# A change to a kernel

A Trainium2 kernel in raw Bass. Each change is traced through the code before it is run; then its result is given, and at the end why.

## The inputs

The reference program's inputs, by name, type and shape:

~~~text
x: float32 [6250, 128]
src: int32 [206250]
dst: int32 [206250]
edge_attr_128: float32 [206250, 128]
L0_gnn_W_w: float32 [128, 128]
L0_gnn_W_b: float32 [128]
L0_gnn_a_w: float32 [256, 1]
L0_gnn_a_b: float32 [1]
L1_gnn_ln_gamma: float32 [128]
L1_gnn_ln_beta: float32 [128]
L1_gnn_phi_w1: float32 [128, 128]
L1_gnn_phi_b1: float32 [128]
L1_gnn_phi_w2: float32 [128, 128]
L1_gnn_phi_b2: float32 [128]
L1_gnn_theta_w: float32 [128, 128]
L1_gnn_theta_b: float32 [128]
L2_gnn_Wl: float32 [128, 128]
L2_gnn_bl: float32 [128]
L2_gnn_Wr: float32 [128, 128]
L2_gnn_br: float32 [128]
L3_gnn_W: float32 [128, 128]
L3_gnn_att_src: float32 [1, 4, 32]
L3_gnn_att_dst: float32 [1, 4, 32]
L3_gnn_bias: float32 [128]
~~~

## The kernel

This version passes the check below. Parts that the changes do not touch are left out, as marked.

~~~python
import concourse.bass as bass
from concourse import mybir
from contextlib import ExitStack
F32 = mybir.dt.float32
I32 = mybir.dt.int32
BF16 = mybir.dt.bfloat16
ALU = mybir.AluOpType
ACT = mybir.ActivationFunctionType
AX = mybir.AxisListType
ENG = mybir.EngineType
P = 128
N, E, D = 6250, 206250, 128
# ... lines 13 to 17 left out
HALF = 16
PAIRS = HALF // 2
# ... lines 20 to 26 left out
W = 132
ROW = D + W
NPX = NTX // 2
QC = NPX // P
# ... lines 31 to 58 left out
        self.taken.append(self.nc.alloc_semaphore(fresh("sem")))
# ... lines 60 to 64 left out
    def __init__(self, eng, sem, start=0):
        self.eng, self.sem, self.n, self.start = eng, sem, 0, start
# ... lines 67 to 71 left out
    def __init__(self, eng, sem, passed, start=0):
# ... lines 73 to 77 left out
def bc(ap, shape):
    return ap.broadcast_to(shape)
def flat(ap):
    return ap.rearrange("p a b -> p (a b)")
def gnn_kernel(nc, ins, out):
# ... lines 83 to 104 left out
    with es:
# ... lines 106 to 118 left out
        with nc.sbuf_tensor([1, NPX], I32) as runs, nc.sbuf_tensor([1, 1], I32) as unsorted:
            with nc.sbuf_tensor([P, 3, ET], I32) as ends:
# ... lines 121 to 123 left out
        with nc.sbuf_tensor([P, NB, W], F32) as agg:
# ... lines 125 to 127 left out
        with nc.sbuf_tensor([P, NB, 3, D], BF16) as tab3, nc.sbuf_tensor([P, NPX], F32) as keep:
            l1_nodes(nc, c, ins, qtab[0:1, :], table1, tab3, keep, loc_by_src)
            l1_edges(nc, c, ins, blk_a, table1, rows, tab3, keep, loc_by_src, running)
        with nc.sbuf_tensor([P, NB, W], F32) as agg:
            c["agg"] = agg
            l1_finish(nc, c, ins, table1, running, last_pairs)
            with nc.sbuf_tensor([P, 2, NJ], BF16) as ends_of, nc.sbuf_tensor([1, NJ], I32) as dst_blk, nc.sbuf_tensor([1, NJ // IG], I32) as src_blk:
                l2_lists(nc, c, qtab, tile_rows, starts, meet_rows, ends_of, dst_blk, src_blk)
                with nc.sbuf_tensor([P, NB, 3, XW], BF16) as parts:
# ... lines 137 to 139 left out
        with nc.sbuf_tensor([P, NB, 2 * HEADS], F32) as seg:
            with nc.sbuf_tensor([P, NTX], F32) as final, nc.sbuf_tensor([P, NPX], F32) as fence, nc.sbuf_tensor([P, NPX, HEADS], F32) as adst:
# ... lines 142 to 146 left out
def constants_phase(nc, ins, c):
    x_sb, ident = c["x"], c["ident"]
    with nc.semaphore() as made, nc.semaphore() as loaded, nc.semaphore() as pool_chain, nc.Block() as block:
# ... lines 150 to 178 left out
def rank_phase(nc, c, ins, ends, blk_a, blk_b, last_pairs, last_pairs_b, runs, unsorted, rows, listed, by_loc, no_by_loc, ordered, qtab):
    es = ExitStack()
    sb = lambda shape, dt=F32: es.enter_context(nc.sbuf_tensor(fresh("buf"), shape, dt))
    sem = PhaseSemaphores(nc)
    es.callback(sem.give_back)
    G, BY_ACT = HALF // 2, NBLK // 2
    ones = c["ones"]
    with es:
        src, dst, after = (ends[:, k, :] for k in range(3))
# ... lines 188 to 205 left out
        padded, pads, dve_chain, pool_chain, counted, prefixed, keyed, sided = (sem() for _ in range(8))
# ... lines 207 to 210 left out
        with nc.Block() as block:
            @block.sync
            def _(sp):
                sp.wait_ge(pads, 1)
                slots = rows.rearrange("(p t) c -> p t c", p=P)
                def fill_pairs(which, count):
                    at = nc.values_load_multi_w_load_instructions(
                        fill[0:1, which], engines=[ENG.SP], min_val=0, max_val=NTR // 2 - 1,
                        skip_runtime_bounds_check_because="a pair to be filled that is not one of the NPX is given its own spare pair where it is made")[1]
# ... lines 220 to 223 left out
                fill_pairs(slice(NFILL // PAIRS * PAIRS, NFILL), NFILL % PAIRS)
# ... lines 225 to 431 left out
            def _(dve):
                ch = Chain(dve, dve_chain)
# ... lines 434 to 448 left out
                def count_sources(n):
# ... lines 450 to 452 left out
                    with dve.Fori(0, (NBLK - BY_ACT) // STEP) as i:
                        lp = Chain(dve, dve_chain, start=i + n)
# ... lines 455 to 461 left out
                    ch = Chain(dve, dve_chain, start=n)
# ... lines 463 to 465 left out
                def count_targets(n):
                    dve.wait_ge(sided, BY_ACT + 1 + NBLK)
                    ch = Chain(dve, dve_chain, start=n)
# ... lines 469 to 471 left out
                def place_blocks(k, n):
                    dve.sem_inc(counted, 1)
                    dve.wait_ge(prefixed, k + 1)
                    ch = Chain(dve, dve_chain, start=n)
# ... lines 476 to 482 left out
                    ch.link(nc.vector.tensor_tensor(reached[:], bc(qno[:].unsqueeze(2), [P, QC, NB]), bc(cum[:, 0:NB].unsqueeze(1), [P, QC, NB]), ALU.is_ge))
# ... lines 484 to 493 left out
                ch = Chain(dve, dve_chain, start=n)
# ... lines 495 to 505 left out
                with dve.Fori(0, NBLK // 2) as i:
                    lp = Chain(dve, dve_chain, start=i * 4 + n)
# ... lines 508 to 516 left out
                ch = Chain(dve, dve_chain, start=n)
# ... lines 518 to 534 left out
                ch = Chain(dve, dve_chain, start=n)
                find_last(ch, 1)
                ch.link(nc.vector.tensor_tensor(reached[:], reached[:], bc(gain[:, 0:NB].unsqueeze(1), [P, QC, NB]), ALU.mult))
# ... lines 538 to 549 left out
def spread_phase(nc, ins, c, blk_b, runs, unsorted, rows, listed, ordered, qtab, lists, loc_rows, fences):
    es = ExitStack()
    sb = lambda shape, dt=F32: es.enter_context(nc.sbuf_tensor(fresh("buf"), shape, dt))
    sem = PhaseSemaphores(nc)
    es.callback(sem.give_back)
    tab, R = c["tab"], 4
    WT = D + 2
    assert NH % R == 0 and R * HALF <= 2 * NB
    with es:
        st, rec, at = sb([P, R, HALF, ROW]), sb([P, R, HALF, 4], I32), sb([P, R, HALF], I32)
        oh, ohT = sb([P, 2, HALF, P]), sb([P, 2, 4 * P])
# ... lines 561 to 565 left out
        loaded, consts, dve_chain, based, hot, turned, ohT_ready, expanded, evacuated, placed, gathering, kept = (sem() for _ in range(12))
# ... lines 567 to 571 left out
        with nc.Block() as block:
# ... lines 573 to 648 left out
            def _(pe):
# ... lines 650 to 652 left out
                with pe.Fori(0, NH // R) as i:
                    for h in range(R):
# ... lines 655 to 664 left out
                        for g in range(4):
                            pe.wait_ge(ohT_ready, 4 * n + (g + 1))
                            turn_onehot(nc, c, oh[:, h % 2], psT, g).then_inc(turned, 1)
# ... lines 668 to 686 left out
            def _(dve):
                ch = Chain(dve, dve_chain)
# ... lines 689 to 692 left out
                both = lambda b: bc(b[:, 0:NPAIR].unsqueeze(2), [P, NPAIR, 2])
                ch.link(nc.vector.tensor_tensor(far[:], both(shift), bc(slot[:].unsqueeze(1), [P, NPAIR, 2]), ALU.is_gt))
# ... lines 695 to 698 left out
                with dve.Fori(0, NH // R) as i:
                    for h in range(R):
                        n = R * i + h
                        lp = Chain(dve, dve_chain, start=n * DV + n0)
# ... lines 703 to 713 left out
                        onehot(nc, c, oh[:, h % 2], i * (R * HALF) + h * HALF).then_inc(hot, 1)
# ... lines 715 to 734 left out
def load_order_by_dst(nc, qtab, lists, idx, loc, final, fence):
    with (nc.sbuf_tensor([P, NPX], I32) as pair_blk, nc.semaphore() as loaded, nc.semaphore() as dve_chain, nc.Block() as block):
# ... lines 737 to 744 left out
        def _(dve):
            ch = Chain(dve, dve_chain)
# ... lines 747 to 784 left out
def product_tensor(nc, pe, m, ident, ready, blocks, weights):
    for g in range(len(GROUPS) + 1):
# ... lines 787 to 795 left out
        if g:
# ... lines 797 to 800 left out
            for t in range(count):
                for k in range(m.terms):
                    last = nc.tensor.matmul(m.psO[:, b, t * P:(t + 1) * P], m.hT[:, b, k, t * P:(t + 1) * P], weights[k], start=(k == 0), stop=(k == m.terms - 1))
# ... lines 804 to 818 left out
def l0_nodes(nc, c, ins, a_src, a_parts, ends):
    es = ExitStack()
    sb = lambda shape, dt=F32: es.enter_context(nc.sbuf_tensor(fresh("buf"), shape, dt))
    sem = lambda: es.enter_context(nc.semaphore(fresh("sem")))
    tab = c["tab"]
    with es:
# ... lines 825 to 827 left out
        loaded, stats, staged, dve_chain = (sem() for _ in range(4))
        emptied, ends_in = sem(), sem()
        with nc.Block() as block:
# ... lines 831 to 861 left out
            def _(dve):
                ch = Chain(dve, dve_chain)
# ... lines 864 to 870 left out
                product_vector(nc, dve, m, lambda g, first, count, ps: nc.vector.tensor_tensor(
                    tab[:, first:first + count, 0:D], ps, bc(wb[:].unsqueeze(1), [P, count, D]), ALU.add))
                dve.wait_ge(m.consumed, len(GROUPS))
                nc.vector.memset(tab[:, :, D:D + 1], 1.0)
                ch.link(nc.vector.tensor_tensor(tmp[:], tab[:, :, 0:D], bc(aw[:, 0:1], [P, NB, D]), ALU.mult))
                ch.link(nc.vector.tensor_reduce(a_src[:], tmp[:], AX.X, ALU.add))
                ch.link(nc.vector.tensor_tensor(tmp[:], tab[:, :, 0:D], bc(aw[:, 1:2], [P, NB, D]), ALU.mult))
# ... lines 878 to 885 left out
def compared(nc, c, oh, locs, count):
    return nc.vector.tensor_tensor(oh, bc(c["iota"][:].unsqueeze(1), [P, count, P]), bc(locs.unsqueeze(2), [P, count, P]), ALU.is_equal)
def onehot(nc, c, oh, tile0):
    for t in range(HALF):
        last = nc.vector.tensor_scalar(oh[:, t, :], c["iota"][:], c["loc"][:, bass.ds(tile0 + t, 1)], None, ALU.is_equal)
# ... lines 891 to 894 left out
def pair_blocks(nc, engine, blk, i, h, ahead=0, R=2):
# ... lines 896 to 898 left out
def sum_pairs(nc, ps, oh, rows, width):
    for q in range(PAIRS):
        for s in range(2):
            last = nc.tensor.matmul(ps[:, q // 3, (q % 3) * W:(q % 3) * W + width], oh[:, 2 * q + s, :], rows[:, 2 * q + s, 0:width],
                                    start=(s == 0), stop=(s == 1))
    return last
def add_pairs(nc, dve, agg, ps, blocks, width, added, i, h, R=2):
    for q in range(PAIRS):
        dve.wait_ge(added, i * (R * PAIRS) + (h * PAIRS + q + 1))
        a = flat(agg[:, bass.ds(blocks[q], 1), 0:width])
        nc.vector.tensor_tensor(a, a, ps[:, q // 3, (q % 3) * W:(q % 3) * W + width], ALU.add).then_inc(added, 1)
def turn_onehot(nc, c, oh, psT, sg):
    for t in range(4):
        last = nc.tensor.transpose(psT[:, sg % 2, t * P:(t + 1) * P], oh[:, 4 * sg + t, :], c["ident"][:])
    return last
def l0_edges(nc, c, ins, blk, a_parts, stored):
    es = ExitStack()
    sb = lambda shape, dt=F32: es.enter_context(nc.sbuf_tensor(fresh("buf"), shape, dt))
    sem = PhaseSemaphores(nc)
    es.callback(sem.give_back)
    agg, R, U = c["agg"], 3, 2 * HALF
    NU, TURN = NT // U, 8
    GROUPS_U = U // TURN
    assert NU % R == 0 and NT + 2 * U <= NTX and GROUPS_U == 4
    with es:
        rows, oh = sb([P, R, U, W]), sb([P, U, P])
        sel, turned_sel = sb([P, 2, U, P], BF16), sb([P, GROUPS_U, TURN, P], BF16)
        iota, ident = sb([P, P], BF16), sb([P, P], BF16)
        ab, e1, e2, p = sb([P, 1]), sb([P, 2, U]), sb([P, 2, U]), sb([P, 2, U])
        mx, m1, mrun, mold, negm, fac = sb([P, 1]), sb([1, 1]), sb([1, 1]), sb([P, 1]), sb([P, 1]), sb([P, 2])
        psA = es.enter_context(nc.psum_tensor(fresh("psum"), [P, 2, 3, 512], F32))
        psT = es.enter_context(nc.psum_tensor(fresh("psum"), [P, TURN, P], BF16))
        psS_ = es.enter_context(nc.psum_tensor(fresh("psum"), [P, 512], F32))
# ... lines 932 to 938 stand in the diff
        def blocks_of(engine, first_pair):
            return nc.values_load_multi_w_load_instructions(
                blk[0:1, bass.ds(first_pair, PAIRS)], engines=[engine], min_val=0, max_val=NB - 1,
                skip_runtime_bounds_check_because=BLOCK_RANGE)[1]
        with nc.Block() as block:
            @block.sync
            def _(sp):
                sp.dma_start(ab[:], row_of(ins["L0_gnn_a_b"]).broadcast_to([P, 1])).then_inc(loaded, 16)
                sp.wait_ge(loaded, 16)
                for s in range(R):
# ... lines 949 to 951 left out
                with sp.Fori(0, NU // R) as i:
                    for u in range(R):
                        for half in range(2):
                            sp.wait_ge(summed, 2 * R * i + (2 * u + half + 1))
# ... lines 956 to 961 left out
            def _(act):
# ... lines 963 to 965 left out
                def exponents(n, k):
                    act.wait_ge(newmax, n + 1)
                    nc.scalar.activation(p[:, k, :], e2[:, k, :], ACT.Exp, bias=negm[:])
                    nc.scalar.activation(fac[:, k:k + 1], mold[:], ACT.Exp, bias=negm[:]).then_inc(weights, 1)
# ... lines 970 to 974 left out
                with act.Fori(0, NU // (2 * R)) as i:
                    for u in range(2 * R):
                        n = 2 * R * i + u
                        act.wait_ge(added, i * (4 * R * PAIRS) + (2 * u * PAIRS + 1))
                        act.wait_ge(weights, n + 1)
                        nc.scalar.activation(flat(agg[:]), flat(agg[:]), ACT.Copy, scale=fac[:, u % 2:u % 2 + 1]).then_inc(scaled, 1)
                        act.wait_ge(got[u % R], 64 * i + 32 * (u // R) + 32)
                        for half in range(2):
                            tiles, of = bass.ds(i * (2 * R * U) + (2 * u + half) * HALF, HALF), slice(half * HALF, (half + 1) * HALF)
                            nc.scalar.copy(c["loc"][:, tiles].unsqueeze(2), rows[:, u % R, of, W - 2:W - 1])
                            nc.scalar.copy(c["idx"][:, tiles].unsqueeze(2), rows[:, u % R, of, W - 1:W].bitcast(I32)).then_inc(saved, 1)
# ... lines 986 to 991 left out
            def _(pe):
                def turn(m, k, g):
                    pe.wait_ge(hot, 2 * m + (g // 2 + 1))
                    pe.wait_ge(evacuated, 4 * m + g)
                    for t in range(TURN):
                        last = nc.tensor.transpose(psT[:, t, :], sel[:, k, TURN * g + t, :], ident[:])
# ... lines 998 to 1008 left out
                def spread_out(n):
                    pe.wait_ge(max_run, n + 1)
                    nc.tensor.matmul(spread_max, c["ones"][0:1, :], mrun[:], start=True, stop=True).then_inc(max_spread, 1)
                def total(n, s, half, pairs):
                    if pairs[0] == 0:
                        pe.wait_ge(weighted, 2 * n + (half + 1))
                    else:
                        pe.wait_ge(newmax, n + 2)
                    for q in pairs:
                        for k in range(2):
                            t = half * HALF + 2 * q + k
                            last = nc.tensor.matmul(psA[:, half, q // 3, (q % 3) * W:(q % 3) * W + D + 1], oh[:, t, :], rows[:, s, t, 0:D + 1],
# ... lines 1021 to 1034 stand in the diff
                    if whole:
                        total(n, s, 1, range(PAIRS // 2, PAIRS))
                    turn(n + 2, k, 2)
                    score(n + 2, 1, blocks)
                    blocks = blocks_of(ENG.PE, first_pair + PAIRS)
                    turn(n + 2, k, 3)
                    score(n + 2, 2, blocks)
                    score(n + 2, 3, blocks)
                pe.wait_ge(numbered, 1)
                step(-2, 0, 0, 0, whole=False)
                turn_max(0)
                spread_out(0)
                step(-1, 1, 0, 2 * PAIRS, whole=False)
                with pe.Fori(0, NU // (2 * R)) as i:
                    for u in range(2 * R):
                        step(2 * R * i + u, u % 2, u % R, i * (4 * R * PAIRS) + (2 * u + 4) * PAIRS)
            @block.vector
            def _(dve):
                def compare(half, k, s, rows_at, weighed=None):
                    if half == 0:
                        dve.wait_ge(got[s], rows_at)
                    if weighed is not None:
                        dve.wait_ge(weighted, 2 * weighed + (half + 1))
                    of = slice(half * HALF, (half + 1) * HALF)
                    nc.vector.tensor_tensor(sel[:, k, of, :], bc(iota[:].unsqueeze(1), [P, HALF, P]), bc(rows[:, s, of, W - 2:W - 1], [P, HALF, P]),
                                            ALU.is_equal).then_inc(hot, 1)
                def finalize(n, k, s):
                    lp = Chain(dve, dve_chain, start=n * DV)
# ... lines 1063 to 1067 left out
                    nc.vector.tensor_reduce(mx[:], e2[:, k, :], AX.X, ALU.max).then_inc(maxed, 1)
                def raise_max(n):
                    lp = Chain(dve, dve_chain, start=n * DV + 3)
                    dve.wait_ge(max_turned, n + 1)
                    lp.link(nc.vector.tensor_reduce(m1[:], highest, AX.X, ALU.max))
                    nc.vector.tensor_tensor(mrun[:], mrun[:], m1[:], ALU.max).then_inc(max_run, 1)
                def renew(n, again=True):
                    dve.wait_ge(max_spread, n + 1)
                    if again:
                        dve.wait_ge(weights, n)
# ... lines 1078 to 1095 stand in the diff
                nc.vector.memset(c["idx"][:, NT:NTX], DUMMY)
                nc.vector.memset(c["loc"][:, NT:NTX], -1.0)
                nc.vector.tensor_copy(iota[:], c["iota"][:])
                nc.vector.tensor_copy(ident[:], c["ident"][:]).then_inc(numbered, 1)
                nc.vector.memset(mrun[:], NEG)
                nc.vector.memset(negm[:], -NEG).then_inc(cleared, 1)
                nc.vector.memset(agg[:], 0.0).then_inc(added, 1)
                dve.wait_ge(loaded, 16)
                dve.wait_ge(cleared, 1)
                dve.wait_ge(numbered, 1)
                compare(0, 0, 0, 32)
                compare(1, 0, 0, 32)
                finalize(0, 0, 0)
                raise_max(0)
                renew(0, again=False)
                compare(0, 1, 1, 32)
                compare(1, 1, 1, 32)
                finalize(1, 1, 1)
                with dve.Fori(0, NU // (2 * R)) as i:
# ... lines 1115 to 1125 stand in the diff
    agg, x = c["agg"], c["x"]
    es = ExitStack()
    sb = lambda shape, dt=F32: es.enter_context(nc.sbuf_tensor(fresh("buf"), shape, dt))
    sem = lambda: es.enter_context(nc.semaphore(fresh("sem")))
    with es:
        z, zi = sb([P, 1]), sb([P, 1])
        ps = es.enter_context(nc.psum_tensor(fresh("psum"), [P, 512], F32))
        dve_chain, zed, total = sem(), sem(), sem()
        with nc.Block() as block:
            @block.tensor
            def _(pe):
                pe.wait_ge(zed, 1)
                nc.tensor.matmul(ps[:, 0:1], c["ones"][:], z[:], start=True, stop=True).then_inc(total, 1)
            @block.vector
            def _(dve):
                ch = Chain(dve, dve_chain)
                nc.vector.tensor_reduce(z[:], agg[:, :, D:D + 1], AX.XY, ALU.add).then_inc(zed, 1)
                dve.wait_ge(total, 1)
                ch.link(nc.vector.reciprocal(zi[:], ps[:, 0:1]))
                ch.link(nc.vector.scalar_tensor_tensor(x[:], agg[:, :, 0:D], zi[:], x[:], ALU.mult, ALU.add))
def store_phase(nc, x_sb, out):
    with nc.semaphore() as stored, nc.Block() as block:
# ... lines 1148 to 1152 left out
def l1_nodes(nc, c, ins, blk_rows, table1, tab3, keep, loc_by_src):
    es = ExitStack()
    sb = lambda shape, dt=F32: es.enter_context(nc.sbuf_tensor(fresh("buf"), shape, dt))
    sem = lambda: es.enter_context(nc.semaphore(fresh("sem")))
    f = c["tab"][:, :, 0:D]
    pairs_of = lambda g: c["loc"][:, g * 2 * P:(g + 1) * 2 * P].rearrange("p (q s) -> p s q", s=2)
    with es:
# ... lines 1160 to 1162 left out
        loaded, blocks_in, dve_chain, tabled, stored, loc_turned, loc_kept, high, low_left, middle = (sem() for _ in range(10))
        own_done, rectified, again_done, normed = (sem() for _ in range(4))
        with nc.Block() as block:
# ... lines 1166 to 1207 left out
            def _(dve):
                ch = Chain(dve, dve_chain)
# ... lines 1210 to 1225 left out
                for g, (first, count) in enumerate(GROUPS):
                    part = f[:, first:first + count]
                    dve.wait_ge(normed, g + 1)
                    ch.link(nc.vector.tensor_tensor(part, part, bc(gb[:, 0:1], [P, count, D]), ALU.mult))
                    nc.vector.tensor_tensor(part, part, bc(gb[:, 1:2], [P, count, D]), ALU.add).then_inc(tabled, 1)
# ... lines 1231 to 1237 left out
BODY = 8
# ... lines 1239 to 1243 left out
def l1_edges(nc, c, ins, blk, table1, stored, tab3, keep, loc_by_src, running):
    es = ExitStack()
    sb = lambda shape, dt=F32: es.enter_context(nc.sbuf_tensor(fresh("buf"), shape, dt))
    sem = PhaseSemaphores(nc)
    es.callback(sem.give_back)
    by_tile = stored.rearrange("(p t) c -> p t c", p=P)
    G = TG * P
    scratch = flat(c["tab"][:])
    oh = scratch[:, 0:BODY * G].rearrange("p (g k) -> p g k", g=BODY)
    ring = scratch[:, BODY * G:BODY * G + PB * P].rearrange("p (q d) -> p q d", q=PB)
    assert BODY * G + PB * P <= NB * W
    with es:
# ... lines 1256 to 1264 left out
        (loaded, numbered, cleared, blank, staged, gathering, loc_staged, keep_staged, turned_hot, hot, partial, s_ps, sT_ready, h_ps, h_ready,
         theta_ps, biased, msg_ready, summed, halfway, added) = (sem() for _ in range(21))
# ... lines 1267 to 1280 left out
        with nc.Block() as block:
            @block.sync
            def _(sp):
# ... lines 1284 to 1297 left out
                sp.wait_ge(cleared, 1)
                sp.dma_start(running[:, NPAIR:NPAIR + 1, :], ring[:, PB - 1:PB, :]).then_inc(blank, 16)
                with sp.Fori(0, NI) as i:
                    for h in range(2):
# ... lines 1302 to 1305 left out
                        sp.wait_ge(added, BODY * i + (4 * h + 4 + ADDED))
# ... lines 1307 to 1343 left out
            def _(pe):
# ... lines 1345 to 1349 left out
                def step(i, j):
# ... lines 1351 to 1353 left out
                    elif isinstance(i, int) and i < 0 and j == 5:
# ... lines 1355 to 1381 left out
                    if inside(i, j, 0):
                        pe.wait_ge(msg_ready, BODY * i + (j + 1))
                        pe.wait_ge(added, BODY * i + (j - 1 + ADDED))
                        for q in range(PG):
                            for k in range(2):
                                t = 2 * q + k
                                last = nc.tensor.matmul(psA[:, j % 2, q * P:(q + 1) * P], oh[:, j, t * P:(t + 1) * P], msg[:, j % 2, t * P:(t + 1) * P],
                                                        start=(k == 0), stop=(k == 1))
                        last.then_inc(summed, 1)
# ... lines 1391 to 1393 left out
                pe.sem_inc(summed, SUMMED)
# ... lines 1395 to 1397 left out
            def _(dve):
                held = {}
                def step(i, j):
# ... lines 1401 to 1409 left out
                    if inside(i, j, 5):
                        if g5 % 4 == 0:
                            dve.wait_ge(loc_staged, at)
                        elif inside(i, j, 0):
                            dve.wait_ge(added, at)
                        col = TG * (g5 % 4)
                        compared(nc, c, oh[:, g5].rearrange("p (t k) -> p t k", t=TG), loc_st[:, g5 // 4, col:col + TG], TG).then_inc(hot, 1)
# ... lines 1417 to 1435 left out
                    if inside(i, j, 1):
# ... lines 1437 to 1439 left out
                        nc.vector.tensor_tensor(m, psT[:, b].rearrange("p (t d) -> p t d", t=TG), bc(b2[:].unsqueeze(1), [P, TG, D]), ALU.add).then_inc(biased, 1)
                        dve.wait_ge(biased, at)
                        nc.vector.tensor_tensor(msg[:, b], msg[:, b], xn[:, (j + 1) % BODY].rearrange("p t d -> p (t d)"), ALU.mult).then_inc(msg_ready, 1)
                    if inside(i, j, 0):
# ... lines 1444 to 1447 left out
                        if not inside(i, j, 5) or g5 % 4 == 0:
                            dve.wait_ge(added, at)
                        dve.wait_ge(summed, at)
                        for q in range(PG):
# ... lines 1452 to 1454 left out
                            nc.vector.scalar_tensor_tensor(ring[:, p, :], ring[:, (p - 1) % PB, :], keep_st[:, h, PG * at_half + q:PG * at_half + q + 1],
                                                           psA[:, j % 2, q * P:(q + 1) * P], ALU.mult, ALU.add).then_inc(added if q else halfway, 1)
                dve.sem_inc(biased, BIASED)
                dve.sem_inc(added, ADDED)
# ... lines 1459 to 1463 left out
                nc.vector.memset(ring[:, PB - 1, :], 0.0).then_inc(cleared, 1)
# ... lines 1465 to 1468 left out
def l1_finish(nc, c, ins, table1, running, last_pairs):
    es = ExitStack()
    sb = lambda shape, dt=F32: es.enter_context(nc.sbuf_tensor(fresh("buf"), shape, dt))
    sem = PhaseSemaphores(nc)
    es.callback(sem.give_back)
    tab, agg, x = c["tab"], c["agg"], c["x"]
    with es:
        w, b, last_pair = sb([D, D]), sb([P, D]), sb([1, NB], I32)
        m, h = NodeProduct(es, nc, sb, sem, 1), sb([P, 2, GB, D])
        loaded, biased, based, summed, staged, known = (sem() for _ in range(6))
        fetched = [sem() for _ in range(NB // KB)]
        EARLY = 4
        def fetch(eng, name, chunk):
            first = chunk * KB
            pairs = nc.values_load_multi_w_load_instructions(
                last_pair[0:1, first:first + KB], engines=[name], min_val=0, max_val=NPAIR,
                skip_runtime_bounds_check_because="a block's last pair is below NPAIR, that of an empty block is NPAIR")[1]
            for k in range(KB):
                eng.dma_start(agg[:, first + k:first + k + 1, 0:D], running[:, bass.ds(pairs[k], 1), :]).then_inc(fetched[chunk], 16)
        with nc.Block() as block:
# ... lines 1489 to 1499 left out
            def _(act):
# ... lines 1501 to 1503 left out
                for g, (first, count) in enumerate(GROUPS):
                    act.wait_ge(summed, g + 1)
# ... lines 1506 to 1513 left out
            def _(dve):
                dve.wait_ge(biased, 16)
                nc.vector.tensor_tensor(x[:], x[:], bc(b[:].unsqueeze(1), [P, NB, D]), ALU.add).then_inc(based, 1)
                dve.wait_ge(loaded, 32)
                for first, count in GROUPS:
                    for chunk in range(first // KB, (first + count - 1) // KB + 1):
                        dve.wait_ge(fetched[chunk], 16 * KB)
                    nc.vector.tensor_tensor(tab[:, first:first + count, 0:D], tab[:, first:first + count, 0:D], agg[:, first:first + count, 0:D], ALU.add).then_inc(summed, 1)
# ... lines 1522 to 1524 left out
def l2_lists(nc, c, qtab, tile_rows, starts, meet_rows, ends_of, dst_blk, src_blk):
    es = ExitStack()
    sb = lambda shape, dt=F32: es.enter_context(nc.sbuf_tensor(fresh("buf"), shape, dt))
    sem = PhaseSemaphores(nc)
# ... lines 1529 to 1531 left out
    with es:
# ... lines 1533 to 1538 left out
        groups_i, groups, total, begun, delta, lift = sb([P, NB], I32), sb([P, NB]), sb([P, NB]), sb([P, NB]), sb([P, NB]), sb([P, QC])
# ... lines 1540 to 1547 left out
        (consts, floated, blk_in, turned, kept, rows_out, zeroed, counted, prefixed, offered, scattered, starts_in, totalled, total_turned, carried,
         carry_turned, listed, listed_out, listed_in, tiles_ready, tiles_turned, known, gathering, lowered, columns, columns_kept, dve_chain) = (sem() for _ in range(27))
# ... lines 1550 to 1552 left out
        with nc.Block() as block:
# ... lines 1554 to 1629 left out
            def _(dve):
                ch = Chain(dve, dve_chain)
# ... lines 1632 to 1638 left out
                ch.link(nc.vector.tensor_tensor(of_blk[:], bc(bno[:].unsqueeze(1), [P, QC, NB]), bc(blkf[:].unsqueeze(2), [P, QC, NB]), ALU.is_equal))
# ... lines 1640 to 1647 left out
                ch.link(nc.vector.tensor_tensor(weighed[:], of_blk[:], bc(pair_count[:].unsqueeze(2), [P, QC, NB]), ALU.mult))
# ... lines 1649 to 1652 left out
                nc.vector.tensor_copy(total[:], psB[:, 0:NB])
# ... lines 1654 to 1657 left out
                ch.link(nc.vector.tensor_tensor_scan(delta[:], total[:], zeros[:], 0.0, ALU.add, ALU.add))
                nc.vector.tensor_tensor(delta[:], delta[:], total[:], ALU.subtract)
                ch.link(nc.vector.tensor_tensor(begun[:], begun[:], groups[:], ALU.subtract))
                ch.link(nc.vector.scalar_tensor_tensor(delta[:], begun[:], float(IG), delta[:], ALU.mult, ALU.subtract))
                ch.link(nc.vector.tensor_tensor(weighed[:], of_blk[:], bc(delta[:].unsqueeze(1), [P, QC, NB]), ALU.mult))
                nc.vector.tensor_reduce(lift[:], weighed[:], AX.X, ALU.add)
                ch.link(nc.vector.tensor_tensor(first[:], run[:], count[:], ALU.subtract))
                ch.link(nc.vector.tensor_tensor(first[:], first[:], bc(psB[:, NB:NB + 1], [P, TPP]), ALU.add))
                nc.vector.tensor_tensor(by_pair(at[:]), by_pair(first[:]), bc(lift[:].unsqueeze(2), [P, QC, 2]), ALU.add)
                nc.vector.tensor_copy(values[:, :, 0:1], tno[:].unsqueeze(2))
                ch.link(nc.vector.scalar_tensor_tensor(by_pair(count[:]), bc(blkf[:].unsqueeze(2), [P, QC, 2]), float(P), by_pair(edge_blk[:, 0, :]), ALU.mult, ALU.add))
# ... lines 1669 to 1680 left out
                ch.link(nc.vector.tensor_tensor(final[:], most[:], bc(psB[0:JR, 128:131].unsqueeze(2), [JR, 3, P]), ALU.max))
# ... lines 1682 to 1696 left out
                for g in range(JR // KG):
                    dve.wait_ge(got[g], 16 * KG)
                    part = gath(g * KG, KG)[:, :, 0:P]
                    nc.vector.tensor_tensor(part, part, bc(lift_of[:, g * KG:(g + 1) * KG].unsqueeze(2), [P, KG, P]), ALU.subtract).then_inc(lowered, 1)
def l2_nodes(nc, c, parts):
    es = ExitStack()
    sb = lambda shape, dt=F32: es.enter_context(nc.sbuf_tensor(fresh("buf"), shape, dt))
    sem = lambda: es.enter_context(nc.semaphore(fresh("sem")))
# ... lines 1705 to 1707 left out
    with es:
        st, rest = NodeStats(sb, sem), sb([P, NB, D])
        dve_chain, stats, raised, left, lowered = (sem() for _ in range(5))
        with nc.Block() as block:
# ... lines 1712 to 1723 left out
            def _(dve):
                ch = Chain(dve, dve_chain)
# ... lines 1726 to 1732 left out
                for g, (first, count) in enumerate(GROUPS):
                    of = slice(first, first + count)
                    dve.wait_ge(raised, g + 1)
                    ch.link(nc.vector.tensor_copy(high[:, of], f[:, of]))
                    nc.vector.tensor_tensor(rest[:, of], f[:, of], high[:, of], ALU.subtract).then_inc(left, 1)
                for g, (first, count) in enumerate(GROUPS):
                    of = slice(first, first + count)
                    dve.wait_ge(lowered, g + 1)
                    nc.vector.tensor_tensor(low[:, of], rest[:, of], middle[:, of], ALU.subtract)
def l2_edges(nc, c, ends_of, dst_blk, src_blk, parts):
    es = ExitStack()
    sb = lambda shape, dt=F32: es.enter_context(nc.sbuf_tensor(fresh("buf"), shape, dt))
    sem = PhaseSemaphores(nc)
    es.callback(sem.give_back)
    agg = c["agg"]
    U, H, R = IG, IG // 2, 3
    with es:
# ... lines 1750 to 1754 left out
        numbered, hot, built, moved, summed, joined, added = (sem() for _ in range(7))
        with nc.Block() as block:
            @block.scalar
            def _(act):
                act.sem_inc(moved, 2)
                with act.Fori(0, NMEET // (R * U)) as i:
                    for h in range(2 * R):
                        g = 2 * R * i + h
                        act.wait_ge(built, g + 1)
                        act.wait_ge(summed, g + 1)
                        nc.scalar.copy(meets[:, h % 2].rearrange("p a k -> p (a k)"), psM[:, h % 2].rearrange("p a k -> p (a k)")).then_inc(moved, 1)
            @block.tensor
            def _(pe):
# ... lines 1768 to 1776 left out
                def apply(g, h, u, i):
# ... lines 1778 to 1786 left out
                    last.then_inc(summed, 1)
                pe.sem_inc(summed, 2)
# ... lines 1789 to 1795 left out
            def _(dve):
                def hot_of(b, at):
                    for to, w in ((hot_dst, 0), (hot_src, 1)):
                        last = nc.vector.tensor_tensor(to[:, b], bc(iota[:].unsqueeze(1), [P, U // 2, P, 2]),
                                                       bc(ends_of[:, w, at].rearrange("p (a t) -> p a t", t=2).unsqueeze(2), [P, U // 2, P, 2]), ALU.is_equal)
                    last.then_inc(hot, 1)
                dve.sem_inc(added, 1)
                dve.sem_inc(joined, R)
                nc.vector.memset(agg[:], 0.0).then_inc(added, 1)
                nc.vector.tensor_copy(iota[:], bc(c["iota"][:].unsqueeze(2), [P, P, 2])).then_inc(numbered, 1)
                dve.wait_ge(numbered, 1)
                hot_of(0, slice(0, U))
                hot_of(1, slice(U, 2 * U))
                with dve.Fori(0, NMEET // (R * U)) as i:
# ... lines 1810 to 1812 left out
                    for h in range(R):
# ... lines 1814 to 1816 left out
                        dve.wait_ge(summed, 2 * u + 4)
                        nc.vector.tensor_reduce(sums[:, h, :], psO[:, h, 0:3 * XW].rearrange("p (w d) -> p d w", w=3), AX.X, ALU.add).then_inc(joined, 1)
                        dve.wait_ge(joined, u + 1 + R)
                        dve.wait_ge(added, u + 2)
                        a = flat(agg[:, bass.ds(blocks[h], 1), 0:D + 1])
                        nc.vector.tensor_tensor(a, a, sums[:, h, 0:D + 1], ALU.add).then_inc(added, 1)
def l2_finish(nc, c, ins):
    es = ExitStack()
    sb = lambda shape, dt=F32: es.enter_context(nc.sbuf_tensor(fresh("buf"), shape, dt))
    sem = lambda: es.enter_context(nc.semaphore(fresh("sem")))
# ... lines 1827 to 1829 left out
    with es:
# ... lines 1831 to 1833 left out
        loaded, dve_chain, ready, squared, rooted = (sem() for _ in range(5))
        with nc.Block() as block:
# ... lines 1836 to 1850 left out
            def _(dve):
                ch = Chain(dve, dve_chain)
# ... lines 1853 to 1856 left out
                for first, count in GROUPS:
                    part = mean[:, first:first + count]
                    nc.vector.tensor_tensor(part, part, bc(deg[:, first:first + count].unsqueeze(2), [P, count, D]), ALU.mult).then_inc(ready, 1)
                product_vector(nc, dve, m, lambda g, first, count, ps: nc.vector.tensor_tensor(
                    o[:, first:first + count], ps, bc(bl[:].unsqueeze(1), [P, count, D]), ALU.add))
# ... lines 1862 to 1868 left out
                ch.link(nc.vector.tensor_tensor(o, o, bc(nrm[:].unsqueeze(2), sh), ALU.mult))
# ... lines 1870 to 1879 left out
def l3_nodes(nc, c, ins, seg, adst, blk_rows):
    es = ExitStack()
    sb = lambda shape, dt=F32: es.enter_context(nc.sbuf_tensor(fresh("buf"), shape, dt))
    sem = lambda: es.enter_context(nc.semaphore(fresh("sem")))
    tab = c["tab"]
    with es:
# ... lines 1886 to 1890 left out
        loaded, stats, staged, dve_chain, tabled, stored, w_turned, w_ready = (sem() for _ in range(8))
        numbered, blocks_in, matched, score_turned, score_kept, spread_out, spread_kept = (sem() for _ in range(7))
        NC_ = NPX // 2
        with nc.Block() as block:
# ... lines 1895 to 1914 left out
            def _(act):
# ... lines 1916 to 1927 left out
                for k in range(HEADS):
                    for half in range(2):
                        act.wait_ge(spread_out, 2 * k + half + 1)
                        nc.scalar.copy(adst[:, half * NC_:(half + 1) * NC_, k:k + 1].rearrange("p q o -> p (q o)"), psD[:, half, 0:NC_]).then_inc(spread_kept, 1)
            @block.tensor
            def _(pe):
# ... lines 1934 to 1942 left out
                for k in range(HEADS):
                    pe.wait_ge(score_kept, k + 1)
                    for half in range(2):
                        if k:
                            pe.wait_ge(spread_kept, 2 * k + half - 1)
                        nc.tensor.matmul(psD[:, half, 0:NC_], score_rows[:, k, :], is_block[:, half * NC_:(half + 1) * NC_], start=True, stop=True).then_inc(spread_out, 1)
            @block.vector
            def _(dve):
                ch = Chain(dve, dve_chain)
# ... lines 1952 to 1964 left out
                for k, score in enumerate((scores_of(tab[:]), seg[:, :, 0:HEADS])):
                    ch.link(nc.vector.tensor_tensor(heads(tmp[:]), features(tab[:]), bc(heads(att[:, k:k + 1]), [P, NB, HEADS, HEAD_DIM]), ALU.mult))
# ... lines 1967 to 1972 left out
def l3_edges(nc, c, adst, final, fence, loc_rows, fences, running3):
    es = ExitStack()
    sb = lambda shape, dt=F32: es.enter_context(nc.sbuf_tensor(fresh("buf"), shape, dt))
    sem = PhaseSemaphores(nc)
    es.callback(sem.give_back)
    S, R = 2 * HEADS, 4
    K = PAIRS * HEADS
    SEL = HEADS + 1
    assert NH % R == 0 and (NH + R) * PAIRS <= NPX
    with es:
        stage, loc_st, rows, oh = sb([P, R, HALF], I32), sb([P, R, HALF]), sb([P, R, HALF, W]), sb([P, R, HALF, P])
        locs, marks, number = sb([P, 2, HALF * P], BF16), sb([K, R, BY_PAIR]), sb([P, 1])
        packed, climbed, tops = sb([P, 2, 2, K]), sb([K, 2, 2 * P]), sb([K, 2, 2, P])
        sel, new = sb([P, 2, HALF, SEL]), sb([P, 2, PAIRS, S])
# ... lines 1987 to 1999 left out
        (staged, gathering, loc_staged, numbered, cleared, blank, blanked, hot, turned_hot, packs, packs_turned, climb, topped, tops_turned, selected,
         tops_summed, had, missing, lifted, shifted, sloped, raised, renewed, dropped, falls, factors, expanded, scored, leaked, zed,
         weights, columns, weighted, turning) = (sem() for _ in range(34))
        got, loc_got, mark_got, kept = ([sem() for _ in range(R)] for _ in range(4))
        summed, scaled, added = [sem() for _ in range(3)], [sem() for _ in range(PAIRS)], [sem() for _ in range(PAIRS)]
# ... lines 2005 to 2022 left out
        with nc.Block() as block:
            @block.sync
            def _(sp):
# ... lines 2026 to 2039 left out
                sp.wait_ge(cleared, 1)
# ... lines 2041 to 2043 left out
                with sp.Fori(0, NH // R) as i:
                    for h in range(R):
# ... lines 2046 to 2049 left out
                        sp.wait_ge(added[PAIRS - 1], R * i + (h + 1 + C))
# ... lines 2051 to 2056 left out
            def _(pool):
# ... lines 2058 to 2062 left out
                with pool.Fori(1, NH // R) as i:
                    for h in range(R):
                        pool.wait_ge(staged, R * i + (h + 1))
                        pool.wait_ge(summed[2], R * i + (h + 1 - R + C - 1))
# ... lines 2067 to 2069 left out
            def _(act):
                def step(i, h):
                    at = at_half(act, i, h)
                    if inside(i, h, 0):
                        act.wait_ge(zed, at)
                        act.wait_ge(added[PAIRS - 1], at)
                        nc.scalar.activation(share.rearrange("p t h o -> p t (h o)"), z[:], ACT.Exp).then_inc(weights, 1)
# ... lines 2077 to 2090 left out
                    if inside(i, h, 2):
                        act.wait_ge(tops_turned, at)
                        nc.scalar.copy(sel[:, b, :, 0:HEADS].rearrange("p (q s) k -> p s q k", s=2), psB[:, 0:2 * K].rearrange("p (s q k) -> p s q k", s=2, k=HEADS))
                        nc.scalar.copy(sel[:, b, :, HEADS:SEL], final[:, bass.ds(R * HALF * i + HALF * (h + 2), HALF)].unsqueeze(2)).then_inc(selected, 1)
# ... lines 2095 to 2105 left out
            def _(pe):
                def step(i, h):
# ... lines 2108 to 2116 left out
                    if inside(i, h, 0):
                        pe.wait_ge(added[PAIRS - 1], at)
                        pe.wait_ge(columns, at)
                        pe.wait_ge(weighted, at)
                        for q in range(PAIRS):
                            for k in range(2):
                                last = nc.tensor.matmul(sums(q), oh[:, h, 2 * q + k, :], rows[:, h, 2 * q + k, :], start=(k == 0), stop=(k == 1))
                            if q in (2, 5, 7):
                                last.then_inc(summed[q // 3], 1)
# ... lines 2126 to 2150 left out
            def _(dve):
# ... lines 2152 to 2156 left out
                def raise_max(i, h, at):
                    b = (h + 1) % 2
                    nc.vector.tensor_copy(fences_h[:, :, 1:], bc(fence[:, bass.ds(R * PAIRS * i + PAIRS * (h + 1), PAIRS)].unsqueeze(1), [P, HEADS, PAIRS]))
                    dve.wait_ge(tops_summed, at)
                    nc.vector.tensor_scalar(absent[:].unsqueeze(2), psS[:, :, HEADS:SEL], -1.0, BIG, ALU.add, ALU.mult).then_inc(missing, 1)
                    nc.vector.tensor_copy(cand[:, :, 0:1], run[:, 1 - b, :, PAIRS:])
                    dve.wait_ge(missing, at)
                    nc.vector.tensor_tensor(best[:], psS[:, :, 0:HEADS], bc(absent[:].unsqueeze(2), [P, PAIRS, HEADS]), ALU.add).then_inc(lifted, 1)
                    dve.wait_ge(had, at)
                    dve.wait_ge(lifted, at)
                    nc.vector.tensor_tensor(best[:], best[:], new[:, b, :, 0:HEADS], ALU.add).then_inc(shifted, 1)
                    dve.wait_ge(shifted, at)
                    nc.vector.scalar_tensor_tensor(cand[:, :, 1:].rearrange("p k q -> p q k"), best[:], SLOPE, best[:], ALU.mult, ALU.max).then_inc(sloped, 1)
                    dve.wait_ge(sloped, at)
                    nc.vector.tensor_tensor_scan(flat(run[:, b]), flat(fences_h[:]), flat(cand[:]), 0.0, ALU.add, ALU.max).then_inc(raised, 1)
                    dve.wait_ge(raised, at)
                    nc.vector.tensor_copy(new[:, b, :, HEADS:].rearrange("p q k -> p k q"), run[:, b, :, 1:]).then_inc(renewed, 1)
                    nc.vector.tensor_tensor(prev[:], run[:, b, :, 0:PAIRS], fences_h[:, :, 1:], ALU.add).then_inc(dropped, 1)
                    dve.wait_ge(dropped, at)
                    nc.vector.tensor_tensor(fall[:, b], prev[:], run[:, b, :, 1:], ALU.subtract).then_inc(falls, 1)
                def step(i, h):
# ... lines 2178 to 2196 left out
                    if inside(i, h, 0):
                        dve.wait_ge(weights, at)
# ... lines 2199 to 2201 left out
                        last.then_inc(weighted, 1)
# ... lines 2203 to 2222 left out
                    if inside(i, h, 0):
# ... lines 2224 to 2226 left out
                        for q in range(PAIRS):
                            to, was = PAIRS * b + q, (PAIRS * b + q - 1) % (2 * PAIRS)
                            dve.wait_ge(added[(q - 1) % PAIRS], at)
                            nc.vector.tensor_tensor(wide(ring[:, to, 0:W]), wide(ring[:, was, 0:W]), bc(factor[:, b, q, :].unsqueeze(2), [P, HEADS, HW]), ALU.mult).then_inc(scaled[q], 1)
                            if q % 3 == 0:
                                dve.wait_ge(summed[q // 3], at)
                            dve.wait_ge(scaled[q], at)
                            nc.vector.tensor_tensor(ring[:, to, 0:W], ring[:, to, 0:W], sums(q), ALU.add).then_inc(added[q], 1)
# ... lines 2235 to 2242 left out
                nc.vector.memset(ring[:, :, W:], NEG).then_inc(cleared, 1)
                nc.vector.memset(run[:], NEG)
                nc.vector.memset(fences_h[:, :, 0:1], -3.0e38)
                dve.wait_ge(cleared, 1)
# ... lines 2247 to 2249 left out
def l3_finish(nc, c, ins, seg, running3, last_pairs):
# ... lines 2251 to 2253 left out
    sem = lambda: es.enter_context(nc.semaphore(fresh("sem")))
    with es:
        agg, bias, last_pair = sb([P, NB, WR]), sb([P, D]), sb([1, NB], I32)
        most, den, of_run, of_self = (sb([P, NB, HEADS]) for _ in range(4))
        biased, known, loaded, dve_chain, topped, shares = (sem() for _ in range(6))
# ... lines 2259 to 2322 left out
~~~

## The check

Each version is built for the chip and then run in the instruction-level simulator with its race detector on. The run must end, and the outputs must be finite and agree with the reference within bounds. A version can fail by a data race, a semaphore race, a deadlock, NaN or inf, wrong values, a read of memory that it has not written, or a refusal by the build. The simulator fills memory that was never written with NaN and refuses most reads of bytes that still belong to an earlier tile.

## Change 1, to the kernel above

~~~diff
--- before.py
+++ after.py
@@ -932,7 +932,7 @@
         psS = psS_[:, 0:3 * U].rearrange("p (t k) -> p t k", k=3)
         highest, spread_max = psA[0:1, 1, 2, 2 * W:2 * W + P], psA[:, 1, 2, 2 * W + P:2 * W + P + 1]
         (loaded, saved, got0, got1, got2, numbered, hot, turned, evacuated, scored, maxed, max_turned, max_run, max_spread, newmax,
-         weights, weighted, summed, scaled, added, cleared, dve_chain) = (sem() for _ in range(22))
+         weights, weighted, summed, scaled, added, cleared, partly, dve_chain) = (sem() for _ in range(23))
         got = (got0, got1, got2)
         by_tile = stored.rearrange("(p t) c -> p t c", p=P)
         DV = 4
@@ -1021,14 +1021,16 @@
                                                     start=(k == 0), stop=(k == 1))
                     if pairs[-1] == PAIRS - 1:
                         last.then_inc(summed, 1)
+                    else:
+                        last.then_inc(partly, 1)
                 def step(n, k, s, first_pair, whole=True):
                     if whole:
                         turn_max(n + 1)
+                        spread_out(n + 1)
                         total(n, s, 0, range(PAIRS))
                     turn(n + 2, k, 0)
                     blocks = blocks_of(ENG.PE, first_pair)
                     if whole:
-                        spread_out(n + 1)
                         total(n, s, 1, range(PAIRS // 2))
                     turn(n + 2, k, 1)
                     score(n + 2, 0, blocks)
@@ -1078,18 +1080,21 @@
                     nc.vector.tensor_scalar(mold[:], negm[:], -1.0, None, ALU.mult).then_inc(cleared, 1)
                     dve.wait_ge(cleared, n + 2)
                     nc.vector.tensor_scalar(negm[:], spread_max, -1.0, None, ALU.mult).then_inc(newmax, 1)
-                def weigh(n, k):
-                    dve.wait_ge(weights, n + 1)
-                    for half in range(2):
-                        of = slice(half * HALF, (half + 1) * HALF)
-                        nc.vector.tensor_tensor(oh[:, of, :], sel[:, k, of, :], bc(p[:, k, of].unsqueeze(2), [P, HALF, P]), ALU.mult).then_inc(weighted, 1)
+                def weigh(n, k, half):
+                    if half == 0:
+                        dve.wait_ge(weights, n + 1)
+                    of = slice(half * HALF, (half + 1) * HALF)
+                    nc.vector.tensor_tensor(oh[:, of, :], sel[:, k, of, :], bc(p[:, k, of].unsqueeze(2), [P, HALF, P]), ALU.mult).then_inc(weighted, 1)
                 def add(n, first_pair, done):
                     for half in range(2):
                         blocks = blocks_of(ENG.DVE, first_pair + half * PAIRS)
                         if half == 0:
                             dve.wait_ge(scaled, n + 1)
-                        dve.wait_ge(summed, 2 * n + (half + 1))
                         for q in range(PAIRS):
+                            if q == 0 and half == 1:
+                                dve.wait_ge(partly, n + 1)
+                            elif q == half * PAIRS // 2:
+                                dve.wait_ge(summed, 2 * n + (half + 1))
                             dve.wait_ge(added, done + (half * PAIRS + q + 1))
                             a = flat(agg[:, bass.ds(blocks[q], 1), 0:D + 1])
                             nc.vector.tensor_tensor(a, a, psA[:, half, q // 3, (q % 3) * W:(q % 3) * W + D + 1], ALU.add).then_inc(added, 1)
@@ -1115,11 +1120,12 @@
                     for u in range(2 * R):
                         n = 2 * R * i + u
                         rows_at = 64 * i + 32 * ((u + 2) // R + 1)
-                        weigh(n, u % 2)
+                        weigh(n, u % 2, 0)
+                        raise_max(n + 1)
+                        weigh(n, u % 2, 1)
+                        renew(n + 1)
                         compare(0, u % 2, (u + 2) % R, rows_at, n)
-                        raise_max(n + 1)
                         compare(1, u % 2, (u + 2) % R, rows_at, n)
-                        renew(n + 1)
                         add(n, i * (4 * R * PAIRS) + 2 * u * PAIRS, i * (4 * R * PAIRS) + 2 * u * PAIRS)
                         finalize(n + 2, u % 2, (u + 2) % R)
 def l0_finish(nc, c):
~~~

### Trace

1. The diff, hunk by hunk.
 - Semaphore list: adds `partly`; 22 becomes 23 semaphores.
 - `total`: when `pairs` does not end at 7, the last matmul increments `partly`.
 - `step`: `spread_out(n + 1)` moves ahead of `total(n, s, 0, ...)`; it writes `spread_max` in psA[:, 1, 2].
 - `weigh`: split per half; touches `oh`, `sel`, `p`, `weights`, `weighted`.
 - `add`: half 1 starts on `partly` and waits on `summed` only from q = 4; reads psA, writes `agg`.
 - Vector loop: the order becomes weigh 0, raise_max, weigh 1, renew, compare 0, compare 1, add, finalize.

2. PSUM layout. `psA` is [P, 2, 3, 512] F32; 512 fp32 are 2048 bytes, one bank, so the halves own three banks each. PAIRS is 8. Pair q sits in bank (half, q // 3) at column (q % 3) * 132. In half 1, pairs 0, 1, 2 are in bank (1,0), pairs 3, 4, 5 in (1,1), and pairs 6, 7 in (1,2). `highest` (columns 264 to 391) and `spread_max` (column 392) are also in (1,2).

3. Counts of `partly`. In each whole step, `range(PAIRS)` ends at 7 (`summed`), `range(PAIRS // 2)` ends at 3 (`partly`), and `range(4, 8)` ends at 7 (`summed`). One `partly` and two `summed` per n. `dve.wait_ge(partly, n + 1)` needs 1 at n = 0 and 2 at n = 1, and continues so to the last n = NU - 1, which needs NU. The two steps with `whole=False` issue no total. The counts agree, and only PE increments `partly`.

4. Which waits does `add` now make? With half = 0, `half * PAIRS // 2` is 0, so q = 0 takes the elif and waits for `summed` 2n + 1. With half = 1, q = 0 waits for `partly` n + 1, and q = 4 waits for `summed` 2n + 2. For data alone, pairs 0 to 3 of half 1 are written before `partly` fires, since the increment is on a matmul and matmuls complete in program order, as the Trainium skill's TensorE page states.

5. Can the new order hang? At n = 0, PE runs turn_max(1), then spread_out(1), which waits for `max_run` 2. DVE raises that in raise_max(1) after weigh(0, 0), which needs `weights` 1 from ACT; that follows `newmax` 1 from renew(0) before the loop. PE then needs `weighted` 1, already given; turn(2, k, 0) needs `hot` 5 from compare(0) after renew(1), and renew(1) needs `max_spread` 2 from the moved spread_out. Next come `weighted` 2 and `newmax` 2, both given before the compares. No cycle appears; a middle n repeats this shifted.

6. Bank (1,2) after the move. Does spread_out(n + 1) meet a DVE reader there? It waits for `max_run` n + 2, incremented after the `highest` reduction, itself behind add(n - 1) on the in-order DVE queue. The next PE write to (1,2) is pairs 6, 7, which wait for `newmax` n + 2, raised by the instruction that reads `spread_max`. That bank is ordered both ways.

7. `weigh` over `oh`: half 0 at n overwrites what total(n - 1, 0) read, and add(n - 1) waited for `summed` 2n - 1. Half 1 follows the q = 4 wait for `summed` 2n. compare(0) overwrites sel[k] half 0 after `weighted` 2n + 1, and compare(1) after 2n + 2. renew(n + 1) waits for `weights` n + 1 before changing `mold` and `negm`. These close.

8. Now the early adds of half 1. Pair 3 is read by `nc.vector.tensor_tensor(a, a, psA[:, half, q // 3, ...])` at bank (1,1), columns 0 to 128, with only `partly` n + 1 (plus `added`) behind it. PE's second part, `total(n, s, 1, range(PAIRS // 2, PAIRS))`, writes pairs 4 and 5 into columns 132 to 260 and 264 to 392 of that same bank, all 128 partitions. Does anything put one before the other?
 - Write first: DVE would have to wait for `summed` 2n + 2 before pair 3. It does so only at q = 4. `scaled` n + 1 comes from ACT, which waits for `added`, `weights` and row arrivals, not for the second part.
 - Read first: PE's printed wait for that part is `newmax` n + 2, raised in renew(n + 1), before add(n) even begins. Between `partly` and the second part PE runs turn(n + 2, k, 1) and score(n + 2, 0). `score` is in left-out, unchanged lines. It cannot hide a wait for this read: in the passing code the half-1 adds followed `summed` 2n + 2, itself produced after that score, so such a wait would have hung.
 Neither direction is ordered.

9. Does disjointness of columns excuse it? The Trainium skill's PSUM page says that TensorE and VectorE touching the same bank and quadrant collide even at disjoint columns, that hardware does not arbitrate, and that guarding must be by bank and quadrant. Bank (1,0), with pairs 0 to 2, is untouched by the second part; the cut at four pairs instead falls inside bank (1,1). With n = 0: `partly` = 1 frees DVE to read pair 3 while PE, having `newmax` = 2, may start pair 4.

10. The old wait `dve.wait_ge(summed, 2 * n + (half + 1))` ahead of the q loop covered exactly this, since all half-1 reads followed all half-1 writes. It went with the hunk. The remaining reuse is covered: total(n + 1, s, 1, range(4)) waits for `weighted` 2n + 4, behind add(n).

11. Forecast. Counts, progress, values and the moved `spread_out` hold. The fault met first is the unordered pair 3 read against the pair 4 and 5 writes in one PSUM bank, available in every trip from n = 0. A PSUM bank conflict report is expected; the remaining doubt is whether the detector judges by ordering or only by overlap in simulated time.

Verdict before the run: it fails with a data race (chance of passing: 12 in 100).

### Result

The version failed with a data race.

~~~text
PsumBankConflict: PSUM bank conflict (core 0): DVE READ(psum_182) and the earlier PE WRITE(psum_182) both use PSUM bank 4, partitions 0-31, and nothing orders them: the earlier instruction is PE instruction #3985 and engine DVE is only synchronized with PE instructions through #3965.
Prior Instruction I-6959 :  PE Matmult out=[dt.float32@psum_182_set+2312:[[3072, 128], [1, 129]]] in=[dt.float32@buf_166_set+3564:[[12672, 128], [1, 129]], dt.float32@buf_167_set+3456:[[4096, 128], [1, 128]]] start_tensor_calc=False stop_tensor_calc=True tile_size=(128, 128) tile_position=(0, 0) 
Current Instruction I-8929 : DVE TensorTensor out=[dt.float32@agg_5895_set:R[DVE_tmp_8934][[6468, 128], [1, 129]]] in=[dt.float32@agg_5895_set:R[DVE_tmp_8934][[6468, 128], [1, 129]], dt.float32@psum_182_set+2048:[[3072, 128], [1, 129]]] op=AluOpType.add  update:S[sem_204]++1
~~~

## Trying a fix

Step 8 found it: DVE's read at element 2048 is pair 3 in bank (1,1), the message's bank 4; PE's write at 2312 is pair 5. `partly` covers pair 3's write only. The `summed` wait must precede q = 3, where that bank begins.

~~~diff
--- before.py
+++ after.py
@@ -1094,5 +1094,5 @@
                             if q == 0 and half == 1:
                                 dve.wait_ge(partly, n + 1)
-                            elif q == half * PAIRS // 2:
+                            elif q == half * 3:
                                 dve.wait_ge(summed, 2 * n + (half + 1))
                             dve.wait_ge(added, done + (half * PAIRS + q + 1))
~~~

Half 0 still waits for `summed` at q = 0. Half 1 adds pairs 0 to 2 after `partly`; PE's second part never touches their bank. Pair 3 now follows `summed` 2n + 2, behind that part's last matmul. No count changes, and PE can reach that increment without these adds. The remaining risk is a second race or cycle hidden in unprinted ACT or `score` lines. Chance of passing: 90 in 100.

The patched version passed the check.

The run confirms that moving half 1's `summed` wait to q = 3 clears the conflict and that no count or cycle failed behind it; the patched version was not run on a chip. The patch cures the fault. It gives up the early add of pair 3, although PE still writes that pair in the first part; the adds of pairs 0 to 2 stay early. The two ranges that `step` passes to `total` are another place: with the cut at pair 6, the second part would write bank (1,2) alone, which the adds reach only after `summed`. That was not run.

## Why change 1 failed

The rule is bank-level exclusion: by the Trainium skill's PSUM page, TensorE and VectorE on one bank and quadrant collide when their accesses overlap in time, even at disjoint columns. Before the change, the `summed` wait ahead of half 1's loop put every half-1 add behind all of that step's half-1 pair writes. A chip is exposed too: by the same page, overlapping accesses raise `PSUM_COLLISION` and mostly return wrong read data.

The trace in hindsight. The trace's forecast was right. Step 8 decided it; step 9 supplied the disjoint-column rule, and step 10 the lost `summed` wait that protected these reads in the original kernel. All three hold.

Step 8 reasoned past the left-out body of `score`, soundly: a wait there on these reads would have hung the original. Step 11's doubt is settled by "nothing orders them". The patched version passed, so no second fault showed behind the first.

To carry over. When one wait on a group of PSUM matmuls is split so that VectorE or ScalarE can start reading early, check that each early read is ordered against every later matmul into the same bank and quadrant, since disjoint columns of one bank do not separate the two engines. A read split at a bank boundary meets this when the later matmuls write none of the banks read early.
